# A change to a kernel

A Trainium2 kernel in raw Bass. Each change is traced through the code before it is run; then its result is given, and at the end why.

## The inputs

The reference program's inputs, by name, type and shape:

~~~text
x: float32 [4, 512, 128]
ctx_768: float32 [4, 77, 96]
mask_BxS_bf1: bool [4, 512]
mask_BxS2_bf1: bool [4, 77]
g_xattn: float32 [2]
g_ffn: float32 [2]
L0_xattn_Wq: float32 [128, 128]
L0_xattn_Wk: float32 [96, 128]
L0_xattn_Wv: float32 [96, 128]
L0_xattn_W_film_in: float32 [128, 256]
L0_xattn_b_film_in: float32 [256]
L0_xattn_W_film_out: float32 [128, 256]
L0_xattn_b_film_out: float32 [256]
L0_xattn_g_norm_in: float32 [128]
L0_xattn_b_norm_in: float32 [128]
L0_xattn_g_norm_out: float32 [128]
L0_xattn_b_norm_out: float32 [128]
L0_xattn_g_ffn: float32 [128]
L0_xattn_b_ffn: float32 [128]
L0_xattn_W1: float32 [128, 512]
L0_xattn_b1: float32 [512]
L0_xattn_W2: float32 [512, 128]
L0_xattn_b2: float32 [128]
L0_xattn_log_dt: float32 [128]
L0_xattn_A_re: float32 [128, 64]
L0_xattn_A_im: float32 [128, 64]
L0_xattn_C_re: float32 [128, 64]
L0_xattn_C_im: float32 [128, 64]
L0_xattn_D_skip: float32 [128]
L0_xattn_mod_gate: float32 []
L0_ffn_W_exp: float32 [128, 512]
L0_ffn_b_exp: float32 [512]
L0_ffn_up_weights: float32 [9, 256, 2, 2]
L0_ffn_up_bias: float32 [512]
L0_ffn_down_weights: float32 [9, 256, 2, 2]
L0_ffn_W_con: float32 [512, 128]
L0_ffn_b_con: float32 [128]
L0_ffn_down_bias: float32 [128]
L1_xattn_Wq: float32 [128, 128]
L1_xattn_bq: float32 [128]
L1_xattn_Wk: float32 [128, 96]
L1_xattn_bk: float32 [128]
L1_xattn_Wv: float32 [128, 96]
L1_xattn_bv: float32 [128]
L1_xattn_Wo: float32 [128, 128]
L1_xattn_bo: float32 [128]
L1_ffn_gate_w: float32 [128, 8]
L1_ffn_Wu: float32 [8, 128, 32]
L1_ffn_Wv: float32 [8, 128, 32]
L1_ffn_Wo: float32 [8, 32, 128]
~~~

## The kernel

This version passes the check below. Parts that the changes do not touch are left out, as marked.

~~~python
from contextlib import ExitStack
import numpy as np
import concourse.bass as bass
from concourse import mybir
B, S, D = 4, 512, 128
P = 128
NT = S // P
SK, DC = 77, 96
H0, DH0, TOPK = 4, 32, 32
H1, DH1 = 16, 8
HID = 512
HT = HID // P
NE, RE = 8, 32
NS = 64
L1, L2 = 32, 16
CH = 256
NP, NQ = L1 // 2 + 1, L2 // 2 + 1
EPS = 1e-5
NEG = -3.0e38
MASKED = -1.0e30
MAGIC = 12582912.0
RG = 4
HG = H1 // RG
FLAT = HG * SK
NCH = (FLAT + P - 1) // P
CROWS = [min(P, FLAT - P * c) for c in range(NCH)]
SPLIT = 3
LOW, HIGH = 5, 4
NB = 9
def columns(parts):
    at, out = 0, {}
    for name, n in parts:
        out[name] = (at, at + n)
        at += n
    return out, at
SMALL, N_SMALL = columns([
# ... lines 37 to 41 left out
FIRST, N_FIRST = columns([("C", P), ("J", P), ("I", P), ("wqT0", P), ("wk0", P), ("ctx", B * SK)])
KGEN, N_KGEN = columns([("logdt", D), ("are", D), ("aim", D), ("c1", D), ("c2", D)])
FILM, N_FILM = columns([("wvT", DC), ("film", 4 * D)])
DFT, N_DFT = columns([("near", 4 * CH), ("icos", 2 * CH), ("isin", 2 * CH), ("tail", 4 * CH)])
FFN, N_FFN = columns([("w1", HID), ("w2", HID)])
BFLY, N_BFLY = columns([
# ... lines 48 to 52 left out
MOE, N_MOE = columns([("gate", NE), ("wu", NE * RE), ("wv", NE * RE), ("wo", 2 * D), ("expand", P)])
ORDER = {
    "pe": """
        s_psin1 center0/0 s_k0 var0/0 s_m0 score0/0 weigh1/3 score1/0 score2/0 center0/1 s_vw score3/0 s_cols var0/1
        vw/0 s_psin0 weigh3/3 score0/1 weigh2/1 weigh1/1 weigh0/3 s_kern0 s_kern1 s_w1 s_qlag s_kern2 attnT/0
        s_kern3 film_in/0 s_pc3 score1/1 xt/0 s_freq dft/0 s_pexp s_qal s_t1 score2/1 s_trig s_wup center0/2 s_bup
        score3/1 s_qexp film_pre/0 var0/2 vw/1 idft/0 film_out/0 center0/3 center1/0 score0/2 var1/0 attnT/1 top2/3
        vw/2 film_in/1 film_pre/1 xt/1 score1/2 dft/1 s_qc ffn_up0/0 s_qarg score2/2 ffn_up1/0 weigh3/1 x1/1 vw/3
        ffn_down/0 weigh2/0 s_t2 var2/0 idft/1 s_wdn center3/0 k1/0 film_out/1 s_pc1 center1/1 var3/0 x1/0 s_consts
        s_pc2 weigh3/2 score3/2 var1/1 fold_up0/0 fold_up1/0 var0/3 fold_down/0 weigh2/3 ffn_up0/1 weigh2/2
        ffn_up1/1 score0/3 center2/0 weigh0/1 k1/1 center4/0 attnT/2 ffn_down/1 film_in/2 mix/2 score1/3 xt/2 var2/1
        var4/0 dft/2 k1/2 mix/1 q/0 center3/1 film_pre/2 var3/1 scoreA0/0 s_ufly score2/3 idft/2 fold_up0/1
        fold_up1/1 film_out/2 s_dhigh fold_down/1 center2/2 weigh1/0 center2/3 scoreA1/0 center1/2 top2/0 scoreA2/0
        var1/2 s_v1 s_kgen0 scoreA3/0 s_misc center4/1 ffn_up0/2 ffn_up1/2 score3/3 maxT/0 keyA0/0 ffn_down/2
        keyA1/0 s_dfly x1/3 mixA0/0 keyA2/0 mixA1/0 s_qsin attnT/3 var4/1 film_in/3 mixA2/0 xt/3 var2/2 dft/3 wo/0
        center3/2 top2/1 k1/3 normA/0 var3/2 q/1 center5/0 var5/0 film_pre/3 idft/3 scoreA0/1 fold_up0/2 film_out/3
        scoreA1/1 fold_up1/2 scoreA2/1 mix/0 s_parg0 center1/3 scoreA3/1 units0/0 logits/0 center2/1 var1/3 maxT/1
        keyA0/1 fold_down/2 ffn_up0/3 ffn_up1/3 keyA1/1 center4/2 ffn_down/3 keyA2/1 s_dlow var4/2 x1/2 var2/3
        weigh0/2 mixA0/1 normA/1 mixA1/1 weigh1/2 mixA2/1 normA/3 center3/3 q/2 expand/0 s_pc0 var3/3 mix/3 wo/1
        units1/0 fold_up0/3 scoreA0/2 center5/1 s_coef fold_up1/3 s_plag scoreA1/2 var5/1 fold_down/3 scoreA2/2
        spread0/0 spread1/0 center4/3 logits/1 var4/3 scoreA3/2 moe_out/0 units0/1 q/3 s_udense units1/1 scoreA0/3
        maxT/2 weigh0/0 scoreA1/3 keyA0/2 scoreA2/3 expand/1 scoreA3/3 keyA1/2 keyA2/2 weigh3/0 s_masks maxT/3
        mixA0/2 mixA1/2 s_parg1 keyA0/3 normA/2 mixA2/2 keyA1/3 mixA0/3 keyA2/3 wo/2 mixA1/3 mixA2/3 center5/2
        spread0/1 spread1/1 var5/2 wo/3 moe_out/1 center5/3 logits/2 var5/3 units0/2 expand/2 units1/2 spread0/2
        spread1/2 logits/3 moe_out/2 units0/3 expand/3 units1/3 spread0/3 spread1/3 top2/2 moe_out/3
    """,
    "act": """
        s_kgen0 s_qlag s_plag center0/0 var0/0 s_m0 s_cols s_qsin s_psin0 s_trig score0/0 score1/0 s_qexp center0/1
        s_pexp var0/1 s_vw score2/0 s_psin1 score3/0 vw/0 attnT/0 s_kern1 s_kern3 score0/1 xt/0 s_freq score1/1
        dft/0 s_t1 s_wup score2/1 center0/2 film_pre/0 score3/1 var0/2 center0/3 center1/0 vw/1 attnT/1 score0/2
        var1/0 vw/2 xt/1 film_pre/1 score1/2 dft/1 ffn_up0/0 ffn_up1/0 center2/0 score2/2 vw/3 var2/0 s_t2 s_wdn
        center3/0 k1/0 center1/1 var3/0 var1/1 score3/2 fold_up0/0 fold_up1/0 var0/3 ffn_up0/1 center4/0 attnT/2
        ffn_up1/1 k1/1 score0/3 center2/1 xt/2 var2/1 var4/0 dft/2 score1/3 k1/2 center3/1 q/0 var3/1 film_pre/2
        score2/3 fold_up0/1 fold_up1/1 center1/2 var1/2 center4/1 ffn_up0/2 ffn_up1/2 maxT/0 score3/3 keyA0/0
        keyA1/0 keyA2/0 attnT/3 var4/1 center2/2 xt/3 normA/0 var2/2 dft/3 center3/2 k1/3 var3/2 q/1 center5/0
        film_pre/3 var5/0 fold_up0/2 fold_up1/2 center1/3 units0/0 logits/0 maxT/1 var1/3 keyA0/1 ffn_up0/3
        ffn_up1/3 keyA1/1 center4/2 center2/3 top2/0 keyA2/1 var4/2 var2/3 normA/1 center3/3 q/2 expand/0 var3/3
        units1/0 fold_up0/3 center5/1 fold_up1/3 var5/1 center4/3 logits/1 top2/1 var4/3 units0/1 q/3 units1/1
        maxT/2 keyA0/2 expand/1 keyA1/2 keyA2/2 maxT/3 keyA0/3 normA/2 keyA1/3 keyA2/3 normA/3 center5/2 var5/2
        center5/3 logits/2 top2/2 var5/3 units0/2 expand/2 units1/2 logits/3 top2/3 units0/3 expand/3 units1/3
    """,
    "dve": """
        s_kgen0 s_masks s_qarg s_k0 s_consts s_parg0 s_coef var0/0 s_parg1 score0/0 score1/0 s_cols s_pc0 score2/0
        score3/0 s_qc var0/1 s_pc1 s_pc2 s_pc3 weigh3/0 score0/1 s_kern1 film_in/0 s_kern3 s_w1 score1/1 mix/0
        score2/1 film_pre/0 s_bup score3/1 film_out/0 var0/2 weigh3/1 score0/2 film_in/1 var1/0 film_pre/1 score1/2
        mix/1 score2/2 var2/0 x1/0 film_out/1 var3/0 score3/2 var1/1 weigh3/2 var0/3 fold_down/0 score0/3 film_in/2
        score1/3 var2/1 var4/0 x1/1 mix/2 film_pre/2 var3/1 scoreA0/0 score2/3 film_out/2 fold_down/1 scoreA1/0
        scoreA2/0 s_v1 var1/2 scoreA3/0 maxT/0 s_misc score3/3 weigh3/3 film_in/3 var4/1 normA/0 var2/2 x1/2 wo/0
        mix/3 var3/2 var5/0 film_pre/3 scoreA0/1 film_out/3 scoreA1/1 scoreA2/1 scoreA3/1 maxT/1 units0/0 var1/3
        fold_down/2 top2/0 var4/2 var2/3 x1/3 normA/1 var3/3 wo/1 units1/0 scoreA0/2 scoreA1/2 var5/1 fold_down/3
        scoreA2/2 spread0/0 spread1/0 top2/1 var4/3 scoreA3/2 moe_out/0 maxT/2 units0/1 units1/1 scoreA0/3 scoreA1/3
        scoreA2/3 scoreA3/3 maxT/3 normA/2 wo/2 normA/3 spread0/1 spread1/1 wo/3 var5/2 moe_out/1 top2/2 var5/3
        units0/2 units1/2 spread0/2 spread1/2 top2/3 moe_out/2 units0/3 units1/3 spread0/3 spread1/3 moe_out/3
    """,
    "pool": """
        s_ufly pick0/0 s_coef weigh0/0 pick1/0 s_qal pick2/0 var0/0 weigh1/0 weigh2/0 pick3/0 weigh3/0 s_udense
        pick0/1 s_dfly s_dlow pick1/1 weigh0/1 mix/0 pick2/1 weigh1/1 pick3/1 weigh2/1 weigh3/1 var0/1 s_dhigh
        pick0/2 mix/1 pick1/2 weigh0/2 k1/0 weigh1/2 pick2/2 pick3/2 weigh2/2 weigh3/2 var0/2 pick0/3 mix/2 s_v1
        pick1/3 weigh0/3 weigh1/3 pick2/3 pick3/3 weigh2/3 weigh3/3 k1/1 var0/3 mix/3 k1/2 k1/3
    """,
}
SCHEDULE = {engine: [(step, int(b or 0)) for step, _, b in (word.partition("/") for word in words.split())]
            for engine, words in ORDER.items()}
CENTERED = [x for x in SCHEDULE["pe"] if x[0].startswith("center") and x[0] != "center2"]
SQUARED = [x for x in SCHEDULE["act"] if x[0].startswith("center")]
SUMMED = [x for x in SCHEDULE["pe"] if x[0].startswith("var")]
VARS = [x for x in SCHEDULE["act"] if x[0].startswith("var")]
PSUM_USE = {
# ... lines 121 to 149 left out
    "s_wup": [("wup", "s_wup")], "s_bup": [("bup", "s_bup")], "s_t2": [("t2", "s_t2")], "s_wdn": [("wdn", "s_wdn")],
    "k1": [("k1", "k1")], "s_v1": [("v1a", "s_v1"), ("v1b", "s_v1")],
}
def place_banks():
    free, held, bank, before, last = list(range(8)), [], {}, {}, {}
    for step, b in SCHEDULE["pe"]:
        for name, until in PSUM_USE.get(step, []):
            i = free.pop(0)
            bank[name, b] = i
            before[name, b] = last.get(i)
            last[i] = (name, b)
            held.append((until, b, i))
        for h in [h for h in held if h[:2] == (step, b)]:
            held.remove(h)
            free.append(h[2])
    return bank, before
BANK, BEFORE = place_banks()
def build(nc, dram, out_dram):
    f32, bf16 = mybir.dt.float32, mybir.dt.bfloat16
    u8 = mybir.dt.uint8
    ALU, ACT, AX = mybir.AluOpType, mybir.ActivationFunctionType, mybir.AxisListType
    ctx = ExitStack()
    with ctx:
        def sb(name, shape, dt=f32):
            return ctx.enter_context(nc.sbuf_tensor(name, shape, dt))
        def sem(name):
            return ctx.enter_context(nc.semaphore(name))
# ... lines 177 to 181 left out
        def part(pack, name, rows=P):
            t, cols = packs[pack]
            a, b = cols[name]
            return t[0:rows, a:b]
        X = sb("X", [P, B, S])
# ... lines 187 to 193 left out
        b1f, bup = sb("b1f", [P, HT + 1]), sb("bup", [P, HT])
        bdn, bo1 = sb("bdn", [P, 1]), sb("bo1", [P, 1])
        tm4, cst = sb("tm4", [P, B * NT]), sb("cst", [P, 4])
        maskf, maskrow = sb("maskf", [1, B, SK]), sb("maskrow", [P, B, H0 * SK], bf16)
        ones_bf = sb("ones_bf", [P, P], bf16)
        M0 = sb("M0", [P, B, H0 * SK])
        wvf, VW = sb("wvf", [DC, 4 * D]), sb("VW", [SK, 2, 4 * D])
        v8 = sb("v8", [P, B, NCH, P])
        KT = sb("KT", [P, 4, D])
# ... lines 203 to 208 left out
        arena = sb("arena", [P, 4 * D * L1])
        def cut(t, at, *shape):
            n = int(np.prod(shape))
            axes = " ".join("abcd"[:len(shape)])
            flat = t[:, at:at + n]
            if len(shape) == 1:
                return flat
            return flat.rearrange(f"p ({axes}) -> p {axes}", **dict(zip("abcd"[1:len(shape)], shape[1:])))
        KP, KQ = cut(arena, 0, D * L1), cut(arena, 14336, D * L2)
        TP, turns = cut(arena, 7680, D * NP), cut(arena, 9856, D * NP)
        QS, QC = cut(arena, 12032, D * NQ), cut(arena, 13184, D * NQ)
        HIDB = cut(arena, 0, 2, HT, S)
# ... lines 221 to 223 left out
        PT = cut(arena, 4736, NCH, RG, S)
        SU = cut(arena, 11584, 2, S)
        XTM = cut(arena, 12608, 2, NT, D)
        XF = cut(arena, 13632, 2, 2, 2, D)
        YZ = cut(arena, 14656, 2, 2, 2, D)
# ... lines 229 to 233 left out
        LG, LR = cut(arena, 15680, 2, NT, 14), cut(arena, 15792, 2, NT, 14)
# ... lines 235 to 239 left out
        MXT = pb[:, 2560:2816].bitcast(bf16)
        MXS = pb[:, 2816:3072].bitcast(bf16).rearrange("p (t r c) -> p t r c", t=NT, r=RG)
        WT = cut(pb, 3584, S)
        G2 = cut(pb, 4224, NT, 2, 32)
        k1s = cut(pb, 4480, 2, SK)
        RS, LO = sb("RS", [P, 2, S]), sb("LO", [P, B, S])
        SQ = LO
        XN, XG, R12 = sb("XN", [P, 2, S]), sb("XG", [P, B, S]), sb("R12", [P, S])
        knear = (LO[:, B - 1, :], XG[:, B - 1, :])
        ASUM, AT = sb("ASUM", [P, 2, NT, SK]), sb("AT", [SK, 2, S])
        MT_t, AO = sb("MT", [P, 8 * 2 * D]), sb("AO", [P, S])
        MT = cut(MT_t, 0, 4, 2, 2 * D)
        names = ("dt", "a", "u", "v", "w", "ea", "th", "sb", "q", "m", "t3", "k1", "k2", "em", "er", "ei",
# ... lines 253 to 255 left out
        V8, R8, E0 = sb("V8", [P, 2, H0, 4, 8]), sb("R8", [P, 2, 2, H0, SK]), sb("E0", [P, 2, H0, SK])
        negm, sel, sm = sb("negm", [P, 2, H0]), sb("sel", [P, 2, H0, SK]), sb("sm", [P, 3, H0])
# ... lines 258 to 261 left out
        psum = [ctx.enter_context(nc.psum_tensor(f"bank{i}", [P, 512], f32)) for i in range(8)]
        def bank(name, b):
            return psum[BANK[name, b]]
# ... lines 265 to 267 left out
        centered, squared, variance, rs_done = sem("centered"), sem("squared"), sem("variance"), sem("rs_done")
        normed = [sem(f"normed{i}") for i in range(6)]
        x_ready = {n: sem(f"ready_{n}") for n in ("xt2", "x1", "x2", "x3")}
        n = ["affined", "scores_ready", "topk_step", "negmax_ready", "exps_done", "selected", "weights_ready",
# ... lines 272 to 280 left out
             "dt_ready", "a_ready", "v_ready0", "w_ready", "ratio_ready", "trig_ready", "ab_ready", "phase_p", "arg_p", "arg_q", "ea_ready", "phase_q", "cos_q", "q_scaled",
# ... lines 282 to 332 left out
        def kern_from(half, j, q):
            return bank(f"kern{half}", 0)[L1 * j:L1 * j + L1, 0:256].rearrange("p (m a q) -> p q a m", a=4, q=4)[:, q, :, :]
        def kern_to(half, j, q):
            return KT[L1 * q:L1 * q + L1, :, 64 * half:64 * half + 64].rearrange("p a (m j) -> p j a m", j=4)[:, j, :, :]
# ... lines 337 to 362 left out
        def _(pe):
            C, J, I = part("first", "C"), part("first", "J"), part("first", "I")
            def claim(name, b):
                former = BEFORE[name, b]
                if former is not None:
                    for semaphore, value in readers(*former):
                        pe.wait_ge(semaphore, value)
                return bank(name, b)
            def mm(out, lhsT, rhs, start=True, stop=True, **kw):
                return nc.tensor.matmul(out, lhsT, rhs, start=start, stop=stop, **kw)
            def center(i, b):
                ready = {0: (x_loaded[b], 16), 1: (x_ready["xt2"], b + 1), 3: (x_ready["x1"], b + 1),
                         4: (x_ready["x2"], b + 1), 5: (x_ready["x3"], b + 1)}[i]
                if i == 0 and b == 0:
                    pe.wait_ge(loaded["first"], 16)
                pe.wait_ge(*ready)
                src = XT2 if i == 1 else X
                mm(claim(f"cen{i}", b)[:, :], C, src[:, b, :]).then_inc(centered, 1)
            def var(i, b):
                pe.wait_ge(squared, SQUARED.index((f"center{i}", b)) + 1)
                mm(claim(f"var{i}", b)[:, :], J, SQ[:, b, :]).then_inc(variance, 1)
            XT2 = XG
# ... lines 385 to 668 left out
        def _(act):
# ... lines 670 to 673 left out
            def a(out, in_, func, **kw):
                need = table_of.get(func, table[0])
                if need != table[0]:
                    nc.scalar.add_instruction(mybir.InstLoadActFuncSet(
                        name=nc.get_next_instruction_name(), act_func_set_id=need, ins=[], outs=[]))
                    table[0] = need
                return nc.scalar.activation(out, in_, func, **kw)
            def linked(ins):
                link[0] += 1
                return ins.then_inc(s["act_link"], 1)
            def settle(back=0):
                act.wait_ge(s["act_link"], link[0] - back)
            for step, b in SCHEDULE["act"]:
                tile = int(step[-1]) if step[-1].isdigit() else 0
                g = NT * b + tile
                if step == "center2":
                    act.wait_ge(s["down_ready"], b + 1)
                    a(SQ[:, b, :], bank("cen1", b)[:, :], ACT.Square, bias=b1f[:, HT:HT + 1]).then_inc(squared, 1)
                elif step.startswith("center"):
                    if step == "center0" and b == B - 1:
                        act.wait_ge(s["freq_ready"], 2)
                    act.wait_ge(centered, CENTERED.index((step, b)) + 1)
                    a(SQ[:, b, :], bank(f"cen{tile}", b)[:, :], ACT.Square).then_inc(squared, 1)
                elif step.startswith("var"):
                    act.wait_ge(variance, SUMMED.index((step, b)) + 1)
                    v = bank(f"var{tile}", b)[:, :]
                    at = VARS.index((step, b))
# ... lines 701 to 705 left out
                    linked(a(RS[:, VARS.index((step, b)) % 2, :], v, ACT.Ln, bias=cst[:, 0:1]))
                    if tile == 0:
                        if b >= 1:
                            act.wait_ge(normed[0], b)
                        linked(a(R12[:, :], v, ACT.Ln, bias=cst[:, 1:2]))
                        settle(1)
                        linked(a(RS[:, VARS.index((step, b)) % 2, :], RS[:, VARS.index((step, b)) % 2, :], ACT.Exp, scale=-0.5))
                        settle(1)
                        a(R12[:, :], R12[:, :], ACT.Exp, scale=-0.5).then_inc(rs_done, 1)
                    else:
                        settle()
                        a(RS[:, VARS.index((step, b)) % 2, :], RS[:, VARS.index((step, b)) % 2, :], ACT.Exp, scale=-0.5).then_inc(rs_done, 1)
                elif step.startswith("scoreA"):
                    pass
                elif step == "maxT":
                    act.wait_ge(s["maxT_ready"], b + 1)
                    if b >= 1:
                        act.wait_ge(s["keys_ready"], RG * NCH * b)
                    a(MXT[:, :], bank("mT", b)[:, :], ACT.Copy).then_inc(s["maxT_copied"], 1)
                elif step.startswith("keyA"):
                    if b >= 1:
# ... lines 727 to 731 left out
                elif step == "normA":
# ... lines 733 to 736 left out
                    settle()
                    a(RSUM[:, :], RSUM[:, :], ACT.Exp, scale=-1.0).then_inc(s["sums_inverted"], 1)
                elif step.startswith("score"):
                    act.wait_ge(s["negmax_ready"], g + 1)
                    if g >= 2:
                        act.wait_ge(s["selected"], g - 1)
                    for h in range(H0):
                        last = a(E0[:, g % 2, h, :], bank(step, b)[:, SK * h:SK * h + SK], ACT.Exp,
                                 bias=negm[:, g % 2, h:h + 1])
                    last.then_inc(s["exps_done"], 1)
                elif step == "attnT":
                    act.wait_ge(s["attnT_ready"], b + 1)
                    if b >= 2:
                        act.wait_ge(s["film_out_ready"], 2 * (b - 1))
                    a(AT[:, b % 2, :], bank("attnT", b)[0:SK, :], ACT.Copy).then_inc(s["attnT_copied"], 1)
                elif step == "vw":
                    act.wait_ge(s["vw_ready"], b + 1)
                    if b >= 2:
                        act.wait_ge(s["film_out_ready"], 2 * (b - 1))
                    a(VW[:, b % 2, :], bank("vw", b)[0:SK, :], ACT.Copy).then_inc(s["vw_copied"], 1)
                elif step == "xt":
# ... lines 758 to 760 left out
                    if b >= 2:
                        act.wait_ge(s["dft_ready"], 2 * (b - 1))
                    a(XTM[:, b % 2, :, :].rearrange("p t d -> p (t d)"), bank("xt", b)[:, :], ACT.Copy).then_inc(s["xt_copied"], 1)
                elif step == "dft":
                    if b == 0:
# ... lines 766 to 882 left out
                    act.wait_ge(s["arg_p"], tile + 1)
# ... lines 884 to 920 left out
        def _(dve):
            XT2 = XG
            link = [0]
            def tt(out, x, y, op):
                return nc.vector.tensor_tensor(out, x, y, op)
            def ts(out, x, s1, s2, op0, op1=None):
                if op1 is None:
                    return nc.vector.tensor_scalar(out, x, s1, None, op0)
                return nc.vector.tensor_scalar(out, x, s1, s2, op0, op1)
            def stt(out, x, sc, y, op0, op1, **kw):
                return nc.vector.scalar_tensor_tensor(out, x, sc, y, op0, op1, **kw)
            def chain(ins):
                link[0] += 1
                ins.then_inc(s["dve_link"], 1)
                dve.wait_ge(s["dve_link"], link[0])
            def linked(ins):
                link[0] += 1
                return ins.then_inc(s["dve_link"], 1)
            def settle(back=0):
                dve.wait_ge(s["dve_link"], link[0] - back)
            def weigh(i, g):
                if i == 0:
                    pass
                elif i == 1:
                    dve.wait_ge(s["selected"], g + 1)
                    linked(nc.vector.tensor_reduce(sm[:, 0, :], sel[:, g % 2, :, :], AX.X, ALU.add))
                elif i == 2:
                    settle()
                    linked(nc.vector.reciprocal(sm[:, 1, :], sm[:, 0, :]))
                else:
                    settle()
                    ts(w4[:, g % 2, :], sm[:, 1, :], tm4[:, g:g + 1], None, ALU.mult).then_inc(s["weights_ready"], 1)
            for step, b in SCHEDULE["dve"]:
# ... lines 954 to 988 left out
                elif step.startswith("score"):
# ... lines 990 to 992 left out
                    for r in range(4):
                        for h in range(H0):
                            src = sc[:, SK * h:SK * h + SK] if r == 0 else R8[:, g % 2, (r - 1) % 2, h, :]
                            n = 8 * r + h
                            if n >= 4:
                                dve.wait_ge(s["topk_step"], base + n - 3)
                            nc.vector.max(V8[:, g % 2, h, r, :], src).then_inc(s["topk_step"], 1)
                        if tile >= 1:
                            weigh(r, g - 1)
                        if r == 1 and g >= 2:
                            dve.wait_ge(s["selected"], g - 1)
                        for h in range(H0):
                            src = sc[:, SK * h:SK * h + SK] if r == 0 else R8[:, g % 2, (r - 1) % 2, h, :]
                            n = 8 * r + 4 + h
                            dve.wait_ge(s["topk_step"], base + n - 3)
                            nc.vector.match_replace(R8[:, g % 2, r % 2, h, :], V8[:, g % 2, h, r, :], src, NEG)\
                                .then_inc(s["topk_step"], 1)
                        if r == 0:
                            if g >= 2:
                                dve.wait_ge(s["exps_done"], g - 1)
                            ts(negm[:, g % 2, :], V8[:, g % 2, :, 0, 0], -1.0, None, ALU.mult).then_inc(s["negmax_ready"], 1)
                elif step == f"weigh{NT - 1}":
# ... lines 1015 to 1113 left out
                elif step == "s_consts":
                    nc.vector.memset(cst[:, 0:1], EPS)
                    nc.vector.memset(cst[:, 1:2], EPS * EPS / (1.0 + EPS))
                    nc.vector.memset(cst[:, 2:3], 1.0).then_inc(s["consts_ready"], 1)
                elif step == "s_masks":
                    linked(nc.vector.memset(maskrow[:, :, :], 0.0))
# ... lines 1120 to 1189 left out
                    dve.wait_ge(s["arg_p"], tile + 1)
# ... lines 1191 to 1253 left out
        def _(pool):
            link = [0]
            def linked(ins):
                link[0] += 1
                return ins.then_inc(s["pool_link"], 1)
            def chain(ins):
                link[0] += 1
                ins.then_inc(s["pool_link"], 1)
                pool.wait_ge(s["pool_link"], link[0])
            def tt(out, x, y, op):
                return nc.gpsimd.tensor_tensor(out, x, y, op)
# ... lines 1265 to 1286 left out
            def dense_low(y):
                for j in range(4):
                    last = tt(bdl[:, j, :].rearrange("p (k i) -> p k i", k=4),
                              y[:, j, :].unsqueeze(1).broadcast_to([P, 4, 32]),
                              part("bfly", "eye4").unsqueeze(2).broadcast_to([P, 4, 32]), ALU.mult)
                return last
            def dense_high(y):
                for j in range(4):
                    last = tt(bdh[:, j, :].rearrange("p (h l) -> p h l", h=16),
                              y[:, j, :].unsqueeze(2).broadcast_to([P, 16, 32]),
                              part("bfly", "eye32").unsqueeze(1).broadcast_to([P, 16, 32]), ALU.mult)
                return last
            for step, b in SCHEDULE["pool"]:
# ... lines 1300 to 1309 left out
                elif step.startswith("pick"):
                    pool.wait_ge(s["topk_step"], 32 * (g + 1))
                    pool.wait_ge(s["exps_done"], g + 1)
                    chain(nc.gpsimd.tensor_scalar(sel[:, g % 2, :, :], R8[:, g % 2, 1, :, :], -1.0e38, None, ALU.is_le))
                    tt(sel[:, g % 2, :, :], sel[:, g % 2, :, :], E0[:, g % 2, :, :], ALU.mult).then_inc(s["selected"], 1)
                elif step.startswith("weigh"):
                    pool.wait_ge(s["selected"], g + 1)
# ... lines 1317 to 1319 left out
                    if b >= 2 and tile == 0:
                        pool.wait_ge(s["attnT_ready"], b - 1)
                    tt(ASUM[:, b % 2, tile, :], dw[:, 0, :], dw[:, 1, :], ALU.add).then_inc(s["attn_summed"], 1)
                    pool.wait_ge(s["attn_summed"], g + 1)
                elif step == "mix":
                    pool.wait_ge(s["dft_copied"], 2 * b + 2)
# ... lines 1326 to 1411 left out
def kernel(**inputs):
# ... lines 1413 to 1416 left out
    def rows(x, n=P):
        x = np.asarray(x, f)
        out = np.zeros((n,) + x.shape[1:], f)
        out[:x.shape[0]] = x
        return out
    def col(x):
        return np.asarray(x, f).reshape(-1, 1)
    def tiles(x):
        x = np.asarray(x, f)
        return np.ascontiguousarray(x.reshape(-1, P, x.shape[1]).transpose(1, 0, 2)).reshape(P, -1)
    def every(x):
        return np.full((P, 1), 1.0, f) if x is None else np.broadcast_to(np.asarray(x, f).reshape(1, 1), (P, 1))
    def pack(cols, n, parts):
        out = np.zeros((P, n), f)
        for name, v in parts.items():
            lo, hi = cols[name]
            assert v.shape == (P, hi - lo), (name, v.shape, hi - lo)
            out[:, lo:hi] = v
        assert set(parts) == set(cols), set(cols) ^ set(parts)
        return out
# ... lines 1437 to 1440 left out
    small = pack(SMALL, N_SMALL, {
# ... lines 1442 to 1445 left out
        "film_one": np.tile(np.array([[1, 0, 1, 0]], f), (P, 1)),
# ... lines 1447 to 1482 left out
    dft = pack(DFT, N_DFT, {
        "near": np.concatenate([tiles(np.cos(turn[:CH])), tiles(np.sin(turn[:CH]))], 1),
        "tail": np.concatenate([tiles(np.cos(turn[ktail])), tiles(np.sin(turn[ktail]))], 1),
        "icos": tiles(np.cos(inv) / CH), "isin": tiles(np.sin(inv) / CH)})
    ffn = pack(FFN, N_FFN, {"w1": np.asarray(a["L0_xattn_W1"]), "w2": tiles(a["L0_xattn_W2"])})
    def low(w):
        w = np.asarray(w)[:LOW].reshape(LOW, 4, 4, 16, 4)
        w = w.transpose(2, 0, 1, 3, 4).reshape(4, 1, -1)
        return np.broadcast_to(w, (4, 32, w.shape[2])).reshape(P, -1)
    def high(w):
        w = np.asarray(w)[LOW:].reshape(HIGH, 1, 8, 32, 4)
        w = np.broadcast_to(w, (HIGH, 4, 8, 32, 4)).transpose(3, 0, 1, 2, 4).reshape(1, 32, -1)
        return np.broadcast_to(w, (4, 32, w.shape[2])).reshape(P, -1)
# ... lines 1496 to 1498 left out
    bfly = pack(BFLY, N_BFLY, {
        "idl": np.tile(idl, (1, 4)), "idh": idh.reshape(P, -1), "eye32": idl,
# ... lines 1501 to 1516 left out
    expand = ((p % 32)[:, None] == (np.arange(P) // RE)[None, :]).astype(f)
# ... lines 1518 to 1520 left out
        "wo": tiles(a["L1_ffn_Wo"].reshape(NE * RE, D)), "expand": expand,
# ... lines 1522 to 1530 left out
    dram = {n: nc.dram_tensor(f"in_{n}", v.shape, mybir.dt.from_np(v.dtype), kind="ExternalInput").ap()
            for n, v in arrays.items()}
    out = nc.dram_tensor("out_x", (B, D, S), mybir.dt.float32, kind="ExternalOutput").ap()
# ... lines 1534 to 1537 left out
~~~

## The check

Each version is built for the chip and then run in the instruction-level simulator with its race detector on. The run must end, and the outputs must be finite and agree with the reference within bounds. A version can fail by a data race, a semaphore race, a deadlock, NaN or inf, wrong values, a read of memory that it has not written, or a refusal by the build. The simulator fills memory that was never written with NaN and refuses most reads of bytes that still belong to an earlier tile.

## Change 1, to the kernel above

~~~diff
--- before.py
+++ after.py
@@ -5,6 +5,7 @@
 B, S, D = 4, 512, 128
 P = 128
 NT = S // P
+HP, HS = P // 2, S // 2
 SK, DC = 77, 96
 H0, DH0, TOPK = 4, 32, 32
 H1, DH1 = 16, 8
@@ -53,62 +54,61 @@
 MOE, N_MOE = columns([("gate", NE), ("wu", NE * RE), ("wv", NE * RE), ("wo", 2 * D), ("expand", P)])
 ORDER = {
     "pe": """
-        s_psin1 center0/0 s_k0 var0/0 s_m0 score0/0 weigh1/3 score1/0 score2/0 center0/1 s_vw score3/0 s_cols var0/1
-        vw/0 s_psin0 weigh3/3 score0/1 weigh2/1 weigh1/1 weigh0/3 s_kern0 s_kern1 s_w1 s_qlag s_kern2 attnT/0
-        s_kern3 film_in/0 s_pc3 score1/1 xt/0 s_freq dft/0 s_pexp s_qal s_t1 score2/1 s_trig s_wup center0/2 s_bup
-        score3/1 s_qexp film_pre/0 var0/2 vw/1 idft/0 film_out/0 center0/3 center1/0 score0/2 var1/0 attnT/1 top2/3
-        vw/2 film_in/1 film_pre/1 xt/1 score1/2 dft/1 s_qc ffn_up0/0 s_qarg score2/2 ffn_up1/0 weigh3/1 x1/1 vw/3
-        ffn_down/0 weigh2/0 s_t2 var2/0 idft/1 s_wdn center3/0 k1/0 film_out/1 s_pc1 center1/1 var3/0 x1/0 s_consts
-        s_pc2 weigh3/2 score3/2 var1/1 fold_up0/0 fold_up1/0 var0/3 fold_down/0 weigh2/3 ffn_up0/1 weigh2/2
-        ffn_up1/1 score0/3 center2/0 weigh0/1 k1/1 center4/0 attnT/2 ffn_down/1 film_in/2 mix/2 score1/3 xt/2 var2/1
-        var4/0 dft/2 k1/2 mix/1 q/0 center3/1 film_pre/2 var3/1 scoreA0/0 s_ufly score2/3 idft/2 fold_up0/1
-        fold_up1/1 film_out/2 s_dhigh fold_down/1 center2/2 weigh1/0 center2/3 scoreA1/0 center1/2 top2/0 scoreA2/0
-        var1/2 s_v1 s_kgen0 scoreA3/0 s_misc center4/1 ffn_up0/2 ffn_up1/2 score3/3 maxT/0 keyA0/0 ffn_down/2
-        keyA1/0 s_dfly x1/3 mixA0/0 keyA2/0 mixA1/0 s_qsin attnT/3 var4/1 film_in/3 mixA2/0 xt/3 var2/2 dft/3 wo/0
-        center3/2 top2/1 k1/3 normA/0 var3/2 q/1 center5/0 var5/0 film_pre/3 idft/3 scoreA0/1 fold_up0/2 film_out/3
-        scoreA1/1 fold_up1/2 scoreA2/1 mix/0 s_parg0 center1/3 scoreA3/1 units0/0 logits/0 center2/1 var1/3 maxT/1
-        keyA0/1 fold_down/2 ffn_up0/3 ffn_up1/3 keyA1/1 center4/2 ffn_down/3 keyA2/1 s_dlow var4/2 x1/2 var2/3
-        weigh0/2 mixA0/1 normA/1 mixA1/1 weigh1/2 mixA2/1 normA/3 center3/3 q/2 expand/0 s_pc0 var3/3 mix/3 wo/1
-        units1/0 fold_up0/3 scoreA0/2 center5/1 s_coef fold_up1/3 s_plag scoreA1/2 var5/1 fold_down/3 scoreA2/2
-        spread0/0 spread1/0 center4/3 logits/1 var4/3 scoreA3/2 moe_out/0 units0/1 q/3 s_udense units1/1 scoreA0/3
-        maxT/2 weigh0/0 scoreA1/3 keyA0/2 scoreA2/3 expand/1 scoreA3/3 keyA1/2 keyA2/2 weigh3/0 s_masks maxT/3
-        mixA0/2 mixA1/2 s_parg1 keyA0/3 normA/2 mixA2/2 keyA1/3 mixA0/3 keyA2/3 wo/2 mixA1/3 mixA2/3 center5/2
-        spread0/1 spread1/1 var5/2 wo/3 moe_out/1 center5/3 logits/2 var5/3 units0/2 expand/2 units1/2 spread0/2
-        spread1/2 logits/3 moe_out/2 units0/3 expand/3 units1/3 spread0/3 spread1/3 top2/2 moe_out/3
+        s_kgen0 s_qarg weigh3/0 center0/0 s_k0 s_vw var0/0 s_m0 center0/1 score0/0 score1/0 s_w1 score2/0 var0/1
+        x1/1 center0/2 score3/0 vw/0 s_t1 s_wup s_bup s_kern0 attnT/0 s_kern1 s_kern2 film_in/0 s_dfly s_kern3
+        s_pexp score0/1 xt/0 score1/1 weigh2/0 s_freq top2/0 weigh0/3 s_qc score2/1 center2/0 dft/0 score3/1
+        center0/3 var0/2 vw/1 s_parg0 film_pre/0 idft/0 score0/2 center1/0 attnT/1 var1/0 vw/2 weigh2/2 s_dlow
+        film_in/1 score1/2 xt/1 dft/1 ffn_up0/0 s_psin1 ffn_up1/0 center2/1 film_out/0 weigh0/2 score2/2 film_pre/1
+        ffn_down/0 idft/1 var2/0 score3/2 s_t2 s_masks center1/1 s_wdn k1/0 center3/0 var3/0 film_out/1 var1/1
+        var0/3 fold_up0/0 s_ufly ffn_up0/1 fold_up1/0 weigh2/1 score0/3 ffn_up1/1 attnT/2 s_consts fold_down/0
+        s_plag film_in/2 score1/3 center4/0 s_qlag weigh0/0 ffn_down/1 xt/2 var4/0 var2/1 top2/1 dft/2 center2/3
+        k1/1 q/0 center3/1 vw/3 var3/1 film_pre/2 scoreA0/0 weigh2/3 score2/3 s_pc0 fold_up0/1 weigh0/1 mix/0 s_qsin
+        fold_up1/1 idft/2 fold_down/1 scoreA1/0 weigh1/0 center1/2 scoreA2/0 top2/2 var1/2 mix/1 film_out/2 mix/3
+        s_v1 scoreA3/0 score3/3 ffn_up0/2 ffn_up1/2 maxT/0 ffn_down/2 keyA0/0 keyA1/0 s_trig mixA0/0 keyA2/0
+        weigh3/3 weigh3/1 mix/2 attnT/3 mixA1/0 weigh3/2 center4/1 film_in/3 mixA2/0 xt/3 weigh1/2 var2/2 var4/1
+        dft/3 center2/2 normA/0 wo/0 center3/2 q/1 k1/2 center5/0 var3/2 film_pre/3 s_cols var5/0 scoreA0/1 idft/3
+        scoreA1/1 fold_up0/2 center1/3 scoreA2/1 fold_up1/2 var1/3 film_out/3 s_qal scoreA3/1 fold_down/2 maxT/1
+        keyA0/1 ffn_up0/3 logits/0 s_coef center4/2 ffn_up1/3 keyA1/1 s_psin0 ffn_down/3 s_pc2 keyA2/1 var4/2 s_pc1
+        var2/3 mixA0/1 s_dhigh mixA1/1 center3/3 mixA2/1 var3/3 units0/0 q/2 expand/0 normA/1 fold_up0/3 wo/1 x1/2
+        fold_up1/3 center5/1 x1/0 s_parg1 scoreA0/2 units1/0 scoreA1/2 var5/1 fold_down/3 scoreA2/2 spread0/0
+        spread1/0 center4/3 logits/1 scoreA3/2 moe_out/0 var4/3 units0/1 units1/1 maxT/2 s_qexp q/3 k1/3 keyA0/2
+        scoreA0/3 x1/3 weigh1/3 s_udense expand/1 scoreA1/3 keyA1/2 scoreA2/3 spread0/1 spread1/1 scoreA3/3 mixA0/2
+        keyA2/2 mixA1/2 maxT/3 keyA0/3 normA/2 mixA2/2 keyA1/3 mixA0/3 wo/2 keyA2/3 center5/2 mixA1/3 mixA2/3 s_pc3
+        normA/3 var5/2 top2/3 moe_out/1 wo/3 logits/2 center5/3 var5/3 expand/2 units0/2 logits/3 units1/2 spread0/2
+        spread1/2 expand/3 units0/3 moe_out/2 units1/3 spread0/3 spread1/3 s_misc moe_out/3 weigh1/1
     """,
     "act": """
-        s_kgen0 s_qlag s_plag center0/0 var0/0 s_m0 s_cols s_qsin s_psin0 s_trig score0/0 score1/0 s_qexp center0/1
-        s_pexp var0/1 s_vw score2/0 s_psin1 score3/0 vw/0 attnT/0 s_kern1 s_kern3 score0/1 xt/0 s_freq score1/1
-        dft/0 s_t1 s_wup score2/1 center0/2 film_pre/0 score3/1 var0/2 center0/3 center1/0 vw/1 attnT/1 score0/2
-        var1/0 vw/2 xt/1 film_pre/1 score1/2 dft/1 ffn_up0/0 ffn_up1/0 center2/0 score2/2 vw/3 var2/0 s_t2 s_wdn
-        center3/0 k1/0 center1/1 var3/0 var1/1 score3/2 fold_up0/0 fold_up1/0 var0/3 ffn_up0/1 center4/0 attnT/2
-        ffn_up1/1 k1/1 score0/3 center2/1 xt/2 var2/1 var4/0 dft/2 score1/3 k1/2 center3/1 q/0 var3/1 film_pre/2
-        score2/3 fold_up0/1 fold_up1/1 center1/2 var1/2 center4/1 ffn_up0/2 ffn_up1/2 maxT/0 score3/3 keyA0/0
-        keyA1/0 keyA2/0 attnT/3 var4/1 center2/2 xt/3 normA/0 var2/2 dft/3 center3/2 k1/3 var3/2 q/1 center5/0
-        film_pre/3 var5/0 fold_up0/2 fold_up1/2 center1/3 units0/0 logits/0 maxT/1 var1/3 keyA0/1 ffn_up0/3
-        ffn_up1/3 keyA1/1 center4/2 center2/3 top2/0 keyA2/1 var4/2 var2/3 normA/1 center3/3 q/2 expand/0 var3/3
-        units1/0 fold_up0/3 center5/1 fold_up1/3 var5/1 center4/3 logits/1 top2/1 var4/3 units0/1 q/3 units1/1
-        maxT/2 keyA0/2 expand/1 keyA1/2 keyA2/2 maxT/3 keyA0/3 normA/2 keyA1/3 keyA2/3 normA/3 center5/2 var5/2
-        center5/3 logits/2 top2/2 var5/3 units0/2 expand/2 units1/2 logits/3 top2/3 units0/3 expand/3 units1/3
+        s_kgen0 s_qlag s_plag center0/0 var0/0 s_vw s_m0 center0/1 s_trig s_psin0 score0/0 score1/0 var0/1 s_qsin
+        score2/0 s_cols s_qexp vw/0 score3/0 s_psin1 center0/2 s_t1 s_pexp attnT/0 s_kern1 s_kern3 score0/1 xt/0
+        s_freq s_wup score1/1 dft/0 center0/3 var0/2 vw/1 score2/1 score3/1 film_pre/0 center1/0 score0/2 attnT/1
+        var1/0 xt/1 vw/2 score1/2 dft/1 ffn_up0/0 film_pre/1 ffn_up1/0 center2/0 score2/2 var2/0 s_t2 center1/1
+        s_wdn score3/2 k1/0 center3/0 var3/0 var1/1 var0/3 fold_up0/0 ffn_up0/1 fold_up1/0 ffn_up1/1 attnT/2
+        score0/3 center4/0 score1/3 center2/1 xt/2 var4/0 var2/1 dft/2 center3/1 q/0 vw/3 var3/1 k1/1 film_pre/2
+        fold_up0/1 score2/3 fold_up1/1 center1/2 var1/2 ffn_up0/2 ffn_up1/2 score3/3 maxT/0 center2/2 keyA0/0
+        keyA1/0 keyA2/0 attnT/3 center4/1 xt/3 normA/0 var2/2 var4/1 dft/3 center3/2 k1/2 q/1 center5/0 film_pre/3
+        var3/2 var5/0 fold_up0/2 center1/3 fold_up1/2 var1/3 maxT/1 keyA0/1 ffn_up0/3 logits/0 ffn_up1/3 top2/0
+        keyA1/1 center4/2 center2/3 keyA2/1 var2/3 var4/2 center3/3 normA/1 var3/3 units0/0 q/2 expand/0 fold_up0/3
+        fold_up1/3 center5/1 units1/0 var5/1 center4/3 logits/1 var4/3 units0/1 units1/1 maxT/2 q/3 k1/3 top2/1
+        keyA0/2 expand/1 keyA1/2 keyA2/2 maxT/3 keyA0/3 normA/2 keyA1/3 keyA2/3 center5/2 normA/3 var5/2 logits/2
+        center5/3 top2/2 var5/3 expand/2 logits/3 top2/3 units0/2 units1/2 units0/3 expand/3 units1/3
     """,
     "dve": """
-        s_kgen0 s_masks s_qarg s_k0 s_consts s_parg0 s_coef var0/0 s_parg1 score0/0 score1/0 s_cols s_pc0 score2/0
-        score3/0 s_qc var0/1 s_pc1 s_pc2 s_pc3 weigh3/0 score0/1 s_kern1 film_in/0 s_kern3 s_w1 score1/1 mix/0
-        score2/1 film_pre/0 s_bup score3/1 film_out/0 var0/2 weigh3/1 score0/2 film_in/1 var1/0 film_pre/1 score1/2
-        mix/1 score2/2 var2/0 x1/0 film_out/1 var3/0 score3/2 var1/1 weigh3/2 var0/3 fold_down/0 score0/3 film_in/2
-        score1/3 var2/1 var4/0 x1/1 mix/2 film_pre/2 var3/1 scoreA0/0 score2/3 film_out/2 fold_down/1 scoreA1/0
-        scoreA2/0 s_v1 var1/2 scoreA3/0 maxT/0 s_misc score3/3 weigh3/3 film_in/3 var4/1 normA/0 var2/2 x1/2 wo/0
-        mix/3 var3/2 var5/0 film_pre/3 scoreA0/1 film_out/3 scoreA1/1 scoreA2/1 scoreA3/1 maxT/1 units0/0 var1/3
-        fold_down/2 top2/0 var4/2 var2/3 x1/3 normA/1 var3/3 wo/1 units1/0 scoreA0/2 scoreA1/2 var5/1 fold_down/3
-        scoreA2/2 spread0/0 spread1/0 top2/1 var4/3 scoreA3/2 moe_out/0 maxT/2 units0/1 units1/1 scoreA0/3 scoreA1/3
-        scoreA2/3 scoreA3/3 maxT/3 normA/2 wo/2 normA/3 spread0/1 spread1/1 wo/3 var5/2 moe_out/1 top2/2 var5/3
-        units0/2 units1/2 spread0/2 spread1/2 top2/3 moe_out/2 units0/3 units1/3 spread0/3 spread1/3 moe_out/3
+        s_consts s_kgen0 s_masks s_qarg s_k0 s_parg0 var0/0 s_coef score0/0 s_parg1 score1/0 s_w1 score2/0 score3/0
+        weigh3/0 var0/1 s_qc s_pc0 s_pc1 s_pc2 s_bup s_pc3 s_cols s_kern1 film_in/0 s_kern3 score0/1 score1/1 mix/0
+        score2/1 score3/1 film_pre/0 film_out/0 var0/2 weigh3/1 score0/2 film_in/1 var1/0 score1/2 mix/1 score2/2
+        film_pre/1 var2/0 film_out/1 x1/0 score3/2 var3/0 var1/1 var0/3 weigh3/2 score0/3 fold_down/0 film_in/2
+        score1/3 var4/0 s_misc var2/1 x1/1 mix/2 var3/1 scoreA0/0 film_pre/2 score2/3 film_out/2 fold_down/1
+        scoreA1/0 scoreA2/0 s_v1 var1/2 scoreA3/0 maxT/0 score3/3 weigh3/3 film_in/3 normA/0 var2/2 x1/2 var4/1 wo/0
+        mix/3 var3/2 var5/0 scoreA0/1 film_pre/3 film_out/3 scoreA1/1 scoreA2/1 scoreA3/1 maxT/1 fold_down/2 var1/3
+        top2/0 var2/3 x1/3 var4/2 var3/3 normA/1 units0/0 wo/1 scoreA0/2 units1/0 scoreA1/2 var5/1 fold_down/3
+        scoreA2/2 spread0/0 spread1/0 moe_out/0 scoreA3/2 maxT/2 var4/3 units0/1 units1/1 top2/1 scoreA0/3 scoreA1/3
+        scoreA2/3 spread0/1 spread1/1 scoreA3/3 maxT/3 normA/2 wo/2 normA/3 var5/2 wo/3 moe_out/1 top2/2 var5/3
+        top2/3 units0/2 units1/2 spread0/2 spread1/2 moe_out/2 units0/3 units1/3 spread0/3 spread1/3 moe_out/3
     """,
     "pool": """
-        s_ufly pick0/0 s_coef weigh0/0 pick1/0 s_qal pick2/0 var0/0 weigh1/0 weigh2/0 pick3/0 weigh3/0 s_udense
-        pick0/1 s_dfly s_dlow pick1/1 weigh0/1 mix/0 pick2/1 weigh1/1 pick3/1 weigh2/1 weigh3/1 var0/1 s_dhigh
-        pick0/2 mix/1 pick1/2 weigh0/2 k1/0 weigh1/2 pick2/2 pick3/2 weigh2/2 weigh3/2 var0/2 pick0/3 mix/2 s_v1
-        pick1/3 weigh0/3 weigh1/3 pick2/3 pick3/3 weigh2/3 weigh3/3 k1/1 var0/3 mix/3 k1/2 k1/3
+        s_ufly s_udense weigh0/0 s_coef weigh1/0 s_qal weigh2/0 weigh3/0 var0/0 s_dfly mix/0 weigh0/1 s_dlow
+        weigh1/1 weigh2/1 weigh3/1 var0/1 s_dhigh mix/1 weigh0/2 var0/2 weigh1/2 k1/0 weigh2/2 weigh3/2 weigh0/3
+        k1/1 mix/2 weigh1/3 var0/3 s_v1 weigh2/3 weigh3/3 mix/3 k1/2 k1/3
     """,
 }
 SCHEDULE = {engine: [(step, int(b or 0)) for step, _, b in (word.partition("/") for word in words.split())]
@@ -147,7 +147,7 @@
     "s_kern0": [("kern0", "s_kern1")], "s_kern2": [("kern1", "s_kern3")],
     "s_freq": [("fr0", "s_freq"), ("fr1", "s_freq")],
     "s_t1": [(f"t1_{i}", "s_t1") for i in range(2)],
-    "s_wup": [("wup", "s_wup")], "s_bup": [("bup", "s_bup")], "s_t2": [("t2", "s_t2")], "s_wdn": [("wdn", "s_wdn")],
+    "s_wup": [("wup", "s_freq")], "s_bup": [("bup", "s_bup")], "s_t2": [("t2", "s_t2")], "s_wdn": [("wdn", "s_wdn")],
     "k1": [("k1", "k1")], "s_v1": [("v1a", "s_v1"), ("v1b", "s_v1")],
 }
 def place_banks():
@@ -194,10 +194,10 @@
         b1f, bup = sb("b1f", [P, HT + 1]), sb("bup", [P, HT])
         bdn, bo1 = sb("bdn", [P, 1]), sb("bo1", [P, 1])
         tm4, cst = sb("tm4", [P, B * NT]), sb("cst", [P, 4])
-        maskf, maskrow = sb("maskf", [1, B, SK]), sb("maskrow", [P, B, H0 * SK], bf16)
+        maskrow = sb("maskrow", [P, B, H0 * SK], bf16)
         ones_bf = sb("ones_bf", [P, P], bf16)
         M0 = sb("M0", [P, B, H0 * SK])
-        wvf, VW = sb("wvf", [DC, 4 * D]), sb("VW", [SK, 2, 4 * D])
+        wvf, VW = sb("wvf", [DC, 4 * D]), sb("VW", [P, 2, 4 * D])
         v8 = sb("v8", [P, B, NCH, P])
         KT = sb("KT", [P, 4, D])
         bflyl, bflyh = sb("bflyl", [P, 2, 4, 32]), sb("bflyh", [P, 2, 4, 16])
@@ -245,10 +245,12 @@
         RS, LO = sb("RS", [P, 2, S]), sb("LO", [P, B, S])
         SQ = LO
         XN, XG, R12 = sb("XN", [P, 2, S]), sb("XG", [P, B, S]), sb("R12", [P, S])
+        ln, ln12 = sb("ln", [P, HS]), sb("ln12", [P, HS])
         knear = (LO[:, B - 1, :], XG[:, B - 1, :])
-        ASUM, AT = sb("ASUM", [P, 2, NT, SK]), sb("AT", [SK, 2, S])
+        ASUM, AT = sb("ASUM", [P, 2, NT, SK]), sb("AT", [P, 2, S])
         MT_t, AO = sb("MT", [P, 8 * 2 * D]), sb("AO", [P, S])
         MT = cut(MT_t, 0, 4, 2, 2 * D)
+        maskf = AT[0:1, 0, 0:B * SK].rearrange("p (b k) -> p b k", b=B)
         names = ("dt", "a", "u", "v", "w", "ea", "th", "sb", "q", "m", "t3", "k1", "k2", "em", "er", "ei",
                  "t1", "t2", "al", "be")
         kt = {x: (MT_t[:, D * i:D * i + D] if i < 16 else AO[:, D * (i - 16):D * (i - 15)]) for i, x in enumerate(names)}
@@ -278,7 +280,7 @@
              "v_ready", "silu_ready", "gated", "experts_ready", "moe_ready", "x4_ready",
              "consts_ready", "act_link", "dve_link", "pool_link",
              "tanh_ready", "cols_ready", "mask_ready", "k0_ready", "k0_masked", "m0_ready", "m0_copied",
-             "dt_ready", "a_ready", "v_ready0", "w_ready", "ratio_ready", "trig_ready", "ab_ready", "phase_p", "arg_p", "arg_q", "ea_ready", "phase_q", "cos_q", "q_scaled",
+             "dt_ready", "a_ready", "v_ready0", "w_ready", "ratio_ready", "trig_ready", "ab_ready", "phase_p", "arg_p", "arg_q", "ea_ready", "pads_ready", "phase_q", "cos_q", "q_scaled",
              "exp_p", "exp_q", "sin_p", "sin_q", "p_done", "qc_done",
              "wvf_ready", "wvf_copied", "vw_ready", "vw_copied", "w1_scaled", "w2_centered", "b1_ready", "b1_done",
              "kern_ready", "kern_copied", "kern_moved", "skip_added", "freq_ready", "freq_copied",
@@ -380,7 +382,10 @@
                 mm(claim(f"cen{i}", b)[:, :], C, src[:, b, :]).then_inc(centered, 1)
             def var(i, b):
                 pe.wait_ge(squared, SQUARED.index((f"center{i}", b)) + 1)
-                mm(claim(f"var{i}", b)[:, :], J, SQ[:, b, :]).then_inc(variance, 1)
+                o = claim(f"var{i}", b)
+                for half in range(2):
+                    last = mm(o[HP * half:HP * half + HP, 0:HS], J[:, 0:HP], SQ[:, b, HS * half:HS * half + HS])
+                last.then_inc(variance, 1)
             XT2 = XG
             for step, b in SCHEDULE["pe"]:
                 tile = int(step[-1]) if step[-1].isdigit() else 0
@@ -696,25 +701,28 @@
                     a(SQ[:, b, :], bank(f"cen{tile}", b)[:, :], ACT.Square).then_inc(squared, 1)
                 elif step.startswith("var"):
                     act.wait_ge(variance, SUMMED.index((step, b)) + 1)
-                    v = bank(f"var{tile}", b)[:, :]
-                    at = VARS.index((step, b))
+                    at, v = VARS.index((step, b)), bank(f"var{tile}", b)[:, 0:HS]
                     if at >= 2:
                         former, e = VARS[at - 2]
                         act.wait_ge(normed[int(former[-1])], e + 1)
                     if b == 0 and tile == 0:
                         act.wait_ge(s["consts_ready"], 1)
-                    linked(a(RS[:, VARS.index((step, b)) % 2, :], v, ACT.Ln, bias=cst[:, 0:1]))
+                    if at >= 1:
+                        act.wait_ge(rs_done, at)
+                    linked(a(ln[:, :], v, ACT.Ln, bias=cst[:, 0:1]))
                     if tile == 0:
+                        linked(a(ln12[:, :], v, ACT.Ln, bias=cst[:, 1:2]))
                         if b >= 1:
                             act.wait_ge(normed[0], b)
-                        linked(a(R12[:, :], v, ACT.Ln, bias=cst[:, 1:2]))
-                        settle(1)
-                        linked(a(RS[:, VARS.index((step, b)) % 2, :], RS[:, VARS.index((step, b)) % 2, :], ACT.Exp, scale=-0.5))
-                        settle(1)
-                        a(R12[:, :], R12[:, :], ACT.Exp, scale=-0.5).then_inc(rs_done, 1)
-                    else:
+                    blocks = [(slice(HP * i, HP * i + HP), j) for j in range(2) for i in range(2)]
+                    settle(1 if tile == 0 else 0)
+                    for at_row, half in blocks:
+                        last = a(RS[at_row, at % 2, HS * half:HS * half + HS], ln[HP * half:HP * half + HP, :], ACT.Exp, scale=-0.5)
+                    if tile == 0:
                         settle()
-                        a(RS[:, VARS.index((step, b)) % 2, :], RS[:, VARS.index((step, b)) % 2, :], ACT.Exp, scale=-0.5).then_inc(rs_done, 1)
+                        for at_row, half in blocks:
+                            last = a(R12[at_row, HS * half:HS * half + HS], ln12[HP * half:HP * half + HP, :], ACT.Exp, scale=-0.5)
+                    last.then_inc(rs_done, 1)
                 elif step.startswith("scoreA"):
                     pass
                 elif step == "maxT":
@@ -746,14 +754,18 @@
                     last.then_inc(s["exps_done"], 1)
                 elif step == "attnT":
                     act.wait_ge(s["attnT_ready"], b + 1)
+                    if b == 0:
+                        act.wait_ge(s["pads_ready"], 1)
                     if b >= 2:
                         act.wait_ge(s["film_out_ready"], 2 * (b - 1))
-                    a(AT[:, b % 2, :], bank("attnT", b)[0:SK, :], ACT.Copy).then_inc(s["attnT_copied"], 1)
+                    a(AT[0:SK, b % 2, :], bank("attnT", b)[0:SK, :], ACT.Copy).then_inc(s["attnT_copied"], 1)
                 elif step == "vw":
                     act.wait_ge(s["vw_ready"], b + 1)
+                    if b == 0:
+                        act.wait_ge(s["pads_ready"], 1)
                     if b >= 2:
                         act.wait_ge(s["film_out_ready"], 2 * (b - 1))
-                    a(VW[:, b % 2, :], bank("vw", b)[0:SK, :], ACT.Copy).then_inc(s["vw_copied"], 1)
+                    a(VW[0:SK, b % 2, :], bank("vw", b)[0:SK, :], ACT.Copy).then_inc(s["vw_copied"], 1)
                 elif step == "xt":
                     act.wait_ge(s["xt_ready"], b + 1)
                     if b == 0:
@@ -940,7 +952,12 @@
                 dve.wait_ge(s["dve_link"], link[0] - back)
             def weigh(i, g):
                 if i == 0:
-                    pass
+                    dve.wait_ge(s["exps_done"], g + 1)
+                    dve.wait_ge(s["topk_step"], 32 * (g + 1))
+                    if g >= 2:
+                        dve.wait_ge(s["attn_summed"], g - 1)
+                    nc.vector.scalar_tensor_tensor(sel[:, g % 2, :, :], R8[:, g % 2, 1, :, :], -1.0e38, E0[:, g % 2, :, :],
+                                                   ALU.is_le, ALU.mult).then_inc(s["selected"], 1)
                 elif i == 1:
                     dve.wait_ge(s["selected"], g + 1)
                     linked(nc.vector.tensor_reduce(sm[:, 0, :], sel[:, g % 2, :, :], AX.X, ALU.add))
@@ -999,8 +1016,6 @@
                             nc.vector.max(V8[:, g % 2, h, r, :], src).then_inc(s["topk_step"], 1)
                         if tile >= 1:
                             weigh(r, g - 1)
-                        if r == 1 and g >= 2:
-                            dve.wait_ge(s["selected"], g - 1)
                         for h in range(H0):
                             src = sc[:, SK * h:SK * h + SK] if r == 0 else R8[:, g % 2, (r - 1) % 2, h, :]
                             n = 8 * r + 4 + h
@@ -1115,6 +1130,8 @@
                     nc.vector.memset(cst[:, 0:1], EPS)
                     nc.vector.memset(cst[:, 1:2], EPS * EPS / (1.0 + EPS))
                     nc.vector.memset(cst[:, 2:3], 1.0).then_inc(s["consts_ready"], 1)
+                    nc.vector.memset(VW[64:P, :, :], 0.0)
+                    nc.vector.memset(AT[64:P, :, :], 0.0).then_inc(s["pads_ready"], 1)
                 elif step == "s_masks":
                     linked(nc.vector.memset(maskrow[:, :, :], 0.0))
                     linked(nc.vector.memset(ones_bf[:, :], 1.0))
@@ -1307,13 +1324,7 @@
                                             ALU.mult, ALU.add).then_inc(s["affined"], 1)
                     nc.gpsimd.tensor_scalar(X[:, b, :], X[:, b, :], 1.0, bA[:, 0:1], ALU.mult, ALU.add)\
                         .then_inc(s["x_biased"], 1)
-                elif step.startswith("pick"):
-                    pool.wait_ge(s["topk_step"], 32 * (g + 1))
-                    pool.wait_ge(s["exps_done"], g + 1)
-                    chain(nc.gpsimd.tensor_scalar(sel[:, g % 2, :, :], R8[:, g % 2, 1, :, :], -1.0e38, None, ALU.is_le))
-                    tt(sel[:, g % 2, :, :], sel[:, g % 2, :, :], E0[:, g % 2, :, :], ALU.mult).then_inc(s["selected"], 1)
                 elif step.startswith("weigh"):
-                    pool.wait_ge(s["selected"], g + 1)
                     pool.wait_ge(s["weights_ready"], g + 1)
                     chain(tt(dw[:, :, :], sel[:, g % 2, :, :], w4[:, g % 2, :].unsqueeze(2).broadcast_to([P, H0, SK]), ALU.mult))
                     chain(tt(dw[:, 0:2, :], dw[:, 0:2, :], dw[:, 2:4, :], ALU.add))
~~~

### Trace

1. The diff in order.
   - `HP, HS = 64, 256` are new.
   - `ORDER` is rewritten on four engines; Pool loses all `pick` steps.
   - The `wup` bank is held until `s_freq`.
   - `maskf` becomes a view of `AT[0:1, 0, 0:308]`; `VW` and `AT` grow from 77 to 128 rows.
   - `ln` and `ln12`, [128, 256] f32, are new.
   - Semaphore `pads_ready` is new.
   - PE `var` becomes two matmuls with 64 output rows.
   - ACT `var` is rewritten around `ln`/`ln12`.
   - ACT `attnT` and `vw` write rows 0:77 and wait for `pads_ready`.
   - DVE `weigh(0, g)` makes `sel`; the `selected` wait at `r == 1` is gone.
   - `s_consts` clears rows 64:128 of `VW` and `AT`.
   - Pool loses `pick` and its `selected` wait.

2. Space. `ln` and `ln12` add 2 × 1024 bytes per partition; the old `maskf` gives back 4·77·4 = 1232. `VW` and `AT` gain rows, not bytes per partition. Growth is 816 bytes; the total cannot be formed from the printed lines.

3. PE `var`. Half 0 writes `o[0:64, 0:256]` from tokens 0..255; half 1 writes `o[64:128, 0:256]` from tokens 256..511. `J[:, 0:HP]` gives 64 stationary columns and K is 128. Does the second start flag spoil the first result? The Trainium skill's PSUM page limits the cleared bits to the quadrants written and leaves data alone; the halves use quadrants 0-1 and 2-3, and neither accumulates. Output starts 0 and 64 are legal column-tile positions. Matmuls complete in program order, so the increment on `last` covers both.

4. ACT `var` values. `v` is `[:, 0:HS]`, all 128 rows, both halves written. `blocks` is (0:64, 0), (64:128, 0), (0:64, 1), (64:128, 1). Block (0:64, 1) writes `RS[0:64, at%2, 256:512]` from `ln[64:128]`: tokens 256..511, correct. The four blocks cover RS entirely. Shifted partitions, 64 rows starting at 0 or 64, are the kind of move `kern_from`/`kern_to` already make in blocks of 32. R12 gets the same from `ln12`. The values match the old ones if J's columns are alike, which its use as a broadcast mean requires.

5. ACT `var` ordering. At `at = 0`, tile 0: Ln gives link 1, Ln12 gives link 2; `settle(1)` waits for 1 before reading `ln`, and `settle()` waits for 2 before reading `ln12`. At `at = 1`, `wait_ge(rs_done, 1)` holds the new Ln until the earlier Exps have read `ln`; `rs_done` sits on the last of eight, and ACT is strict FIFO, the same shape as `exps_done` on the last of four heads. For tile > 0, `settle(0)` covers the only Ln. RS slot reuse at `at >= 2` keeps the `normed` wait; R12 reuse keeps `wait_ge(normed[0], b)` ahead of the R12 Exps. The last trip repeats this with a larger `at`. Closed.

6. Pads. `VW[64:P]` and `AT[64:P]` are cleared by DVE in `s_consts`; ACT later writes rows 0:77, overlapping 64..76. Can the clear land after the copy? `vw/0` and `attnT/0` both wait for `pads_ready >= 1`, on the second memset, behind the first in DVE's FIFO. Batch 1 follows on the same ACT queue. Rows 77..127 are then zero in both operands, so a 128-row contraction of `VW` with `AT` adds zero, never NaN. PE reaches them through `attnT_copied` and `vw_copied`, raised after that wait.

7. `maskf` in AT slot 0, row 0. The memset touches only rows 64 up, so its load is not disturbed. ACT `attnT/0` overwrites row 0; is the mask read by then? `attnT/0` needs `attnT_ready`, hence Pool's sums, DVE `weights_ready`, and DVE instructions queued after `s_masks`. The DVE list has `s_masks` third, ahead of `score0/0`. The overwrite is ordered behind the read. The view's shape stays [1, 4, 77], and 308 fits in 512.

8. `weigh(0, g)`. The operation is `(R8 <= -1e38) * E0`, the product the two Pool instructions made; both inputs are SBUF, start at partition 0, and are [128, 4, 77]. R8 completeness: 4 rounds of 8 increments make 32 per tile, and the wait is `32 * (g + 1)`. E0: `exps_done >= g + 1`. The old reader of `sel` slot g%2 is Pool tile g-2: `attn_summed >= g - 1` means tile g-2 is summed. `weigh(1, g-2)` on DVE also read that slot; `weigh(2)` settled its link.

9. Waits that left. At `r == 1`, R8 half 1 is overwritten; its reader is now DVE's own `weigh(0, g-2)`, and `weigh(1, g-2)` already waited for `selected`. Pool's `sel` read follows `weights_ready`, issued after that same wait. ACT's E0 rewrite still waits for `selected >= g - 1`. For the last tile of a batch the call is in the left-out `weigh3` body; whether it includes i = 0 is unseen, though the old `if i == 0: pass` suits a full range of 4.

10. Does the new DVE wait on Pool close a loop? g = 2 runs in `score3/0` and needs Pool `weigh0/0`, behind only `s_ufly s_udense`; its weights come from DVE `score1/0`. g = 3 in `weigh3/0` needs `weigh1/0`, behind `s_coef`, which DVE issues before `score0/0`. g = 4 in `score1/1` needs `weigh2/0`, behind `s_qal`; ACT `s_qexp` and DVE `s_qc` precede that point. g = 6 in `score3/1` needs `weigh0/1`, behind Pool `mix/0`, which needs ACT `dft/0`, listed before ACT `score2/1`; PE `dft/0` precedes `score3/1`. Last: g = 15 in `weigh3/3` needs `weigh1/3`, behind `k1/1` and `mix/2`; ACT `dft/2` and `k1/1` both precede ACT `score2/3`. No cycle in these.

11. Banks. ACT runs `s_wup` after `s_freq`, while PE now runs `s_wup` before `s_kern0`. If the bank returned at `s_wup`, a later claim before `s_freq` could wait on ACT work that itself waits on PE. Holding it to `s_freq` removes that; PE has `s_wup` ahead of `s_freq`, so the release fires. Whether eight banks suffice depends on the rest of `PSUM_USE`, which is left out, as is `readers`. PE `score2/1` now precedes `dft/0`, while DVE `mix/0` precedes DVE `score2/1`; the preceding score readers, `score0/1` and `score1/1`, come before `mix/0`, so no visible loop forms.

12. Weighing. No printed line fails. The riskiest new access is DVE's overwrite of `sel[:, g % 2]` while Pool may be reading it; `dve.wait_ge(s["attn_summed"], g - 1)` closes it. What remains is a possible deadlock or bank shortage from the new orders in unseen lines. The forecast is a pass.

Verdict before the run: it passes the check (chance of passing: 75 in 100).

### Result

The version passed the check.

## Why change 1 passed

A near version failed with a data race:

~~~text
RaceCondition: Single-core race (core 0)
WRITE(ln) without proper synchronization with prior op READ(ln) which is Activation instruction #231, but this WRITE is only synchronized with Activation instructions through #229.
Prior Instruction I-1860 : ACT Activation out=[dt.float32@RS_set+66048:[[1024, 64], [1, 256]]] in=[dt.float32@ln_set:[[256, 64], [1, 256]], 0, -0.5, 0] func=ActivationFunctionType.Exp 
Current Instruction I-1865 : ACT Activation wait:S[normed2]>=1 out=[dt.float32@ln_set:[[256, 128], [1, 256]]] in=[dt.float32@bank1_set:[[512, 128], [1, 256]], dt.float32@cst_set:[[4, 128], [1, 1]], 1, 0] func=ActivationFunctionType.Ln  update:S[act_link]++1
~~~

From that version to this one:

~~~diff
--- before.py
+++ after.py
@@ -708,4 +708,6 @@
                     if b == 0 and tile == 0:
                         act.wait_ge(s["consts_ready"], 1)
+                    if at >= 1:
+                        act.wait_ge(rs_done, at)
                     linked(a(ln[:, :], v, ACT.Ln, bias=cst[:, 0:1]))
                     if tile == 0:
~~~

The weakest place is the shared scratch `ln`. Every ACT `var` step rewrites all of it, and four Exps of the step before read it. RS alternates two slots, so its `normed` wait looks back to `at - 2`; it says nothing about the Exps of step `at - 1`.

The near version lacks `act.wait_ge(rs_done, at)`. Its message names that pair: the Ln I-1865, carrying `S[normed2]>=1`, writes `ln`, while the Exp I-1860 reads it. The wait on `normed2` makes the former `var2/0`, index 4 of `VARS`, so the writer is `var1/1` at 6. The reader is likely `var3/0` at 5.

The added wait demands `rs_done >= 6` there. Each `var` step raises it once, on its last Exp, so six mean that steps 0 to 5 have finished reading. For tile 0 the last Exp is the eighth, so `ln12` is covered too.

The rule comes from the message: queue order on ACT did not count as ordering a write after an earlier read. ScalarE's strict FIFO stands in the Trainium skill's TensorE page. Harm on the chip without the line: not run.

The trace in hindsight. Step 5 decided it: it pairs the new Ln with the earlier Exps and quotes `wait_ge(rs_done, 1)`. Step 12 ranked the `sel` overwrite riskiest, while the near run failed on `ln`, already closed in step 5.

Left-out lines carry part of steps 6 (the contraction of `VW` with `AT`), 7 (where `maskf` is read), 9 (the `weigh3` body), 10 (the Pool step bodies) and 11 (`PSUM_USE`, `readers`). The pass settles, for this simulator, the bank count, the new orders' freedom from deadlock and the space total.

To carry over. When a change adds a single-slot scratch between two activations of a repeated step, check that each rewrite waits for the previous step's readers, since a wait sized for a two-slot buffer reaches only the step before that.
